# A change to a kernel

A Trainium2 kernel in Tile for eight cores. Each change is traced through the code before it is run; then its result is given, and at the end why.

## The inputs

From the reference program:

~~~python
kernel_name = 'mk_recurrent_d1_jaxref_r8_dbb3de'
_drawn_inputs = setup_float32
def setup_float32(seed: int=0):
    np.random.seed(seed)
    _w = jnp.asarray
    def _L0_attn_setup():
        import jax, jax.numpy as jnp
        import numpy as np
        D_MODEL, NUM_HEADS, D_HEAD, SEQ, BATCH = (128, 16, 64, 512, 1)
        key = jax.random.key(0)
        ks = jax.random.split(key, 5)
        scale = 1.0 / np.sqrt(D_MODEL)
        x = jax.random.normal(ks[0], (BATCH, SEQ, D_MODEL), dtype=jnp.float32)
        W_K = jax.random.normal(ks[1], (NUM_HEADS, D_HEAD, D_MODEL), dtype=jnp.float32) * scale
        W_Q = jax.random.normal(ks[2], (NUM_HEADS, D_HEAD, D_MODEL), dtype=jnp.float32) * scale
        W_V = jax.random.normal(ks[3], (NUM_HEADS, D_HEAD, D_MODEL), dtype=jnp.float32) * scale
        W_O = jax.random.normal(ks[4], (D_MODEL, NUM_HEADS * D_HEAD), dtype=jnp.float32) * scale
        return {'x': x, 'W_K': W_K, 'W_Q': W_Q, 'W_V': W_V, 'W_O': W_O}
    _L0_attn_in = _L0_attn_setup()
    def _L0_ffn_setup():
        import jax, jax.numpy as jnp
        import numpy as np
        HIDDEN = 128
        INTER = 512
        key = jax.random.key(0)
        k1, k2, k3, k4, k5 = jax.random.split(key, 5)
        hidden_states = jax.random.normal(k1, (4, 256, HIDDEN), dtype=jnp.float32)
        W1 = jax.random.normal(k2, (HIDDEN, INTER), dtype=jnp.float32) * (1.0 / np.sqrt(HIDDEN))
        b1 = jax.random.normal(k3, (INTER,), dtype=jnp.float32) * 0.02
        W2 = jax.random.normal(k4, (INTER, HIDDEN), dtype=jnp.float32) * (1.0 / np.sqrt(INTER))
        b2 = jax.random.normal(k5, (HIDDEN,), dtype=jnp.float32) * 0.02
        return {'hidden_states': hidden_states, 'W1': W1, 'b1': b1, 'W2': W2, 'b2': b2}
    _L0_ffn_in = _L0_ffn_setup()
    _d = {'L0_attn_x': _L0_attn_in['x'], 'L0_attn_W_K': _L0_attn_in['W_K'], 'L0_attn_W_Q': _L0_attn_in['W_Q'], 'L0_attn_W_V': _L0_attn_in['W_V'], 'L0_attn_W_O': _L0_attn_in['W_O'], 'L0_ffn_W1': _L0_ffn_in['W1'], 'L0_ffn_b1': _L0_ffn_in['b1'], 'L0_ffn_W2': _L0_ffn_in['W2'], 'L0_ffn_b2': _L0_ffn_in['b2']}
    _x0 = _d['L0_attn_x']
    _d['L0_attn_x'] = jax.random.normal(jax.random.fold_in(jax.random.key(0), 1), (4, 1024, 128), dtype=_x0.dtype)
    del _x0
    return _d
def setup_float32(seed=0):
    import zlib
    import numpy as np
    out = dict(_drawn_inputs(seed))
    spreads = {}
    factors = {'L0_ffn_b1': 8.0, 'L0_ffn_b2': 8.0}
    for name, (base, spread) in spreads.items():
        noise = np.random.default_rng([zlib.crc32(name.encode()), seed]).standard_normal(out[name].shape)
        drawn = base * np.exp(spread * noise) if base else spread * noise
        out[name] = jnp.asarray(drawn.astype(out[name].dtype))
    for name, factor in factors.items():
        out[name] = (out[name] * factor).astype(out[name].dtype)
    return out
def setup_inputs():
    return {k: jnp.asarray(v).astype(jnp.bfloat16) for k, v in setup_float32(0).items()}
~~~

## The kernel

This version passes the check below.

~~~python
import concourse.bass as bass
from concourse import mybir
from concourse.masks import make_identity
BF = mybir.dt.bfloat16
F32 = mybir.dt.float32
ACTF = mybir.ActivationFunctionType
ALU = mybir.AluOpType
ET = mybir.EngineType
def input_shard_spec():
    return {
        "L0_attn_x": (("core_a", "core_b"), None, None),
        "L0_attn_W_K": ("hbm", None, None),
        "L0_attn_W_Q": ("hbm", None, None),
        "L0_attn_W_V": ("hbm", None, None),
        "L0_attn_W_O": (None, "hbm"),
    }
def kernel(tc, ins, outs):
    nc = tc.nc
    x, out = ins["L0_attn_x"], outs[0]
    psum = bass.MemoryType.PSUM
    with (
        tc.tile_pool(name="const", bufs=1) as cp,
        tc.tile_pool(name="work", bufs=2) as wp,
        tc.tile_pool(name="pt", bufs=8) as ptp,
        tc.tile_pool(name="ps_s", bufs=3, space=psum) as ps_s,
        tc.tile_pool(name="ps_z", bufs=1, space=psum) as ps_z,
        tc.tile_pool(name="ps_m", bufs=1, space=psum) as ps_m,
        tc.manual_schedule(engines={ET.PE, ET.Activation, ET.DVE}),
    ):
        xs = cp.tile([128, 4, 2, 128], BF, name="xs")
        xv = x[0].rearrange("(j p t) d -> p j t d", p=128, t=2)
        nc.sync.dma_start(out=xs[:, 0], in_=xv[:, 0])
        wq = cp.tile([128, 4, 128], BF, name="wq")
        wk = cp.tile([128, 4, 128], BF, name="wk")
        wv = cp.tile([128, 4, 128], BF, name="wv")
        wo = cp.tile([128, 4, 128], BF, name="wo")
        def wview(w):
            return w[:, :, :].rearrange("n h d -> (n h) d").rearrange("(p c) d -> p c d", p=128)
        nc.gpsimd.dma_start(out=wk[:], in_=wview(ins["L0_attn_W_K"]))
        nc.sync.dma_start(out=wq[:], in_=wview(ins["L0_attn_W_Q"]))
        for j in range(1, 4):
            nc.sync.dma_start(out=xs[:, j], in_=xv[:, j])
        nc.sync.dma_start(out=wv[:], in_=wview(ins["L0_attn_W_V"]))
        w1 = cp.tile([128, 4, 128], BF, name="w1")
        nc.sync.dma_start(out=w1[:], in_=ins["L0_ffn_W1"][:, :].rearrange("h (c i) -> h c i", c=4))
        b1 = cp.tile([128, 4], BF, name="b1")
        b2 = cp.tile([128, 128], BF, name="b2")
        with nc.allow_non_contiguous_dma("small bias loads"):
            nc.sync.dma_start(out=b1[:], in_=ins["L0_ffn_b1"][:].rearrange("(c i) -> i c", c=4))
            nc.sync.dma_start(out=b2[:], in_=ins["L0_ffn_b2"][:].partition_broadcast(128))
        w2 = cp.tile([128, 4, 128], BF, name="w2")
        nc.sync.dma_start(out=w2[:], in_=ins["L0_ffn_W2"][:, :].rearrange("(c i) h -> i c h", c=4))
        nc.sync.dma_start(out=wo[:], in_=ins["L0_attn_W_O"][:, :].rearrange("d (c f) -> d c f", c=4))
        eps = cp.tile([128, 1], F32, name="eps")
        nc.vector.memset(eps[:], 1e-5)
        ident = cp.tile([128, 128], BF, name="ident")
        make_identity(nc, ident[:])
        va = cp.tile([128, 8, 8, 65], BF, name="va")
        nc.gpsimd.memset(va[:, :, :, 64:65], 1.0)
        mv = cp.tile([128, 4, 2, 2], F32, name="mv")
        std = cp.tile([128, 4, 2], F32, name="std")
        rstd = cp.tile([128, 4, 2], F32, name="rstd")
        xn = cp.tile([128, 4, 2, 128], BF, name="xn")
        xh = cp.tile([128, 4, 2, 128], F32, name="xh")
        def ln_stat(j):
            sts = []
            for t in range(2):
                st = wp.tile([128, 6], F32, name="st", bufs=8)
                nc.vector.bn_stats(out=st[:], in_=xs[:, j, t])
                sts.append(st)
            for t in range(2):
                nc.vector.bn_aggr(out=mv[:, j, t], in_=sts[t][:])
        def ln_std(a, b):
            nc.scalar.activation(std[:, a:b], mv[:, a:b, :, 1], ACTF.Sqrt, bias=eps[:])
        def ln_rstd(a, b):
            nc.vector.reciprocal(rstd[:, a:b], std[:, a:b])
        def ln_norm(j, eng):
            for t in range(2):
                eng.tensor_scalar(
                    out=xn[:, j, t], in0=xs[:, j, t], scalar1=mv[:, j, t, 0:1], scalar2=rstd[:, j, t : t + 1],
                    op0=ALU.subtract, op1=ALU.mult,
                )
        wqT = cp.tile([128, 512], BF, name="wqT")
        wkT = cp.tile([128, 512], BF, name="wkT")
        wvT = cp.tile([128, 512], BF, name="wvT")
        woT = cp.tile([128, 4, 128], BF, name="woT")
        def wtrans(src, dst, scale=1.0, engine="act", il=True):
            p = ps_s.tile([128, 4, 128], BF, name="wtp", tag="s")
            for c in range(4):
                nc.tensor.transpose(p[:, c], src[:, c], ident[:])
            d = dst.rearrange("d (p c) -> d c p", c=4) if il else dst.rearrange("d (c p) -> d c p", c=4)
            if engine == "act":
                nc.scalar.activation(d, p[:], ACTF.Copy, scale=scale)
            else:
                nc.vector.tensor_scalar(out=d, in0=p[:], scalar1=scale, scalar2=None, op0=ALU.mult)
        xnT = cp.tile([128, 1024], BF, name="xnT")
        kq = cp.tile([128, 4, 2, 1024], BF, name="kq")
        def evict(engine, dst, src):
            if engine == "act":
                nc.scalar.copy(dst, src)
            else:
                nc.vector.tensor_copy(dst, src)
        def xtrans(jj):
            p = ps_m.tile([128, 2, 128], BF, name="xtp", tag="m")
            for t in range(2):
                nc.tensor.transpose(p[:, t], xn[:, jj, t], ident[:])
            nc.vector.tensor_copy(
                xnT[:, jj * 256 : jj * 256 + 256].rearrange("d (p t) -> d t p", t=2), p[:]
            )
        def kqproj(cs, jj, engine="dve"):
            p = ps_s.tile([128, len(cs), 2, 256], F32, name="kqp", tag="s")
            cols = slice(jj * 256, jj * 256 + 256)
            for i, c in enumerate(cs):
                for k, w in enumerate((wkT, wqT)):
                    nc.tensor.matmul(p[:, i, k], w[:, c * 128 : c * 128 + 128], xnT[:, cols], start=True, stop=True)
            evict(engine, kq[:, cs[0] : cs[-1] + 1, :, cols], p[:])
        def vproj(jj, engine="dve"):
            p = ps_s.tile([128, 2, 8, 64], F32, name="vp", tag="s")
            for t in range(2):
                kt = 2 * jj + t
                nc.tensor.matmul(p[:, t].rearrange("p h e -> p (h e)"), xnT[:, kt * 128 : kt * 128 + 128], wvT[:], start=True, stop=True)
            evict(engine, va[:, 2 * jj : 2 * jj + 2, :, 0:64], p[:])
        hT = cp.tile([128, 4, 1024], BF, name="hT")
        g = cp.tile([128, 4, 2, 128], F32, name="g")
        def ffn_h(jj):
            p = ps_s.tile([128, 4, 256], F32, name="hp", tag="s")
            cols = slice(jj * 256, jj * 256 + 256)
            for k in range(4):
                nc.tensor.matmul(p[:, k], w1[:, k], xnT[:, cols], start=True, stop=True)
            for k in range(4):
                nc.vector.tensor_scalar(
                    out=hT[:, k, cols], in0=p[:, k], scalar1=b1[:, k : k + 1], scalar2=0.0,
                    op0=ALU.add, op1=ALU.max,
                )
        def ffn_y(jj):
            p = ps_m.tile([128, 2, 128], F32, name="yp", tag="m")
            for t in range(2):
                for k in range(4):
                    hv = hT[:, k, jj * 256 : jj * 256 + 256].rearrange("i (p t) -> i t p", t=2)
                    nc.tensor.matmul(p[:, t], hv[:, t], w2[:, k], start=(k == 0), stop=(k == 3))
            y = wp.tile([128, 2, 128], F32, name="y")
            nc.vector.tensor_tensor(out=y[:], in0=p[:], in1=b2[:].unsqueeze(1).to_broadcast([128, 2, 128]), op=ALU.add)
            th = wp.tile([128, 2, 128], F32, name="th")
            nc.scalar.activation(th[:], y[:], ACTF.Tanh, scale=0.5)
            yt = wp.tile([128, 2, 128], F32, name="yt")
            nc.gpsimd.tensor_tensor(out=yt[:], in0=th[:], in1=y[:], op=ALU.mult)
            nc.gpsimd.tensor_tensor(out=g[:, jj], in0=yt[:], in1=y[:], op=ALU.add)
            ydone.add(jj)
        ydone = set()
        units = []
        for jj in range(4):
            for c in range(4):
                units.append((jj, c, [2 * jj, 2 * jj + 1], True))
                for k in range(0, 2 * jj, 2):
                    units.append((jj, c, [k, k + 1], False))
        pts = {}
        def scores(u):
            jj, c, kts, diag = units[u]
            p = ps_s.tile([128, 2, 512], F32, name="sp", tag="s")
            for i, kt in enumerate(kts):
                q0 = 128 if (diag and i == 1) else 0
                n = 256 - q0
                for hh in range(2):
                    rows = slice(hh * 64, hh * 64 + 64)
                    nc.tensor.matmul(
                        p[:, hh, i * 256 : i * 256 + n],
                        kq[rows, c, 0, kt * 128 : kt * 128 + 128],
                        kq[rows, c, 1, jj * 256 + q0 : jj * 256 + 256],
                        start=(i == 0), stop=(i == 1), skip_group_check=True,
                    )
            pt = ptp.tile([128, 2, 512], BF, name="pt")
            w = 384 if diag else 512
            nc.scalar.activation(pt[:, :, 0:w], p[:, :, 0:w], ACTF.Exp, scale=0.125)
            if diag:
                v = pt[:].rearrange("p h (s q) -> p h s q", s=2)[:, :, :, 0:128]
                nc.gpsimd.affine_select(
                    out=v, in_=v, pattern=[[0, 2], [0, 2], [1, 128]], compare_op=ALU.is_ge, fill=0.0,
                    base=0, channel_multiplier=-1,
                )
            pts[u] = pt
        zps = {}
        zTs = {}
        rden = cp.tile([128, 64], F32, name="rden")
        def av(u):
            jj, c, kts, diag = units[u]
            first = diag
            last = u + 1 == len(units) or units[u + 1][3]
            if first:
                zps[jj, c] = ps_z.tile([128, 2, 2, 65], F32, name="zp", tag="z")
            z = zps[jj, c]
            pt = pts.pop(u)
            st = first
            for i, kt in enumerate(kts):
                for hh in range(2):
                    for t in range(2):
                        if diag and i == 1:
                            if t == 0:
                                continue
                            lhs = pt[:, hh, 256:384]
                        else:
                            lhs = pt[:, hh, i * 256 + t * 128 : i * 256 + t * 128 + 128]
                        nc.tensor.matmul(
                            z[:, t, hh], lhs, va[:, kt, 2 * c + hh], start=st, stop=last and i == 1,
                            skip_group_check=True,
                        )
                        st = False
            if last:
                zfin(jj, c)
        def zfin(jj, c):
            z = zps.pop((jj, c))
            r = rden[:, (jj * 4 + c) * 4 : (jj * 4 + c) * 4 + 4]
            nc.vector.reciprocal(r.rearrange("p (t h) -> p t h", t=2), z[:, :, :, 64])
            zs = wp.tile([128, 2, 2, 64], BF, name="zs", bufs=5)
            nc.vector.tensor_tensor(
                out=zs[:], in0=z[:, :, :, 0:64],
                in1=r.rearrange("p (t h) -> p t h", t=2).unsqueeze(3).to_broadcast([128, 2, 2, 64]), op=ALU.mult,
            )
            zTs[jj, c] = zs
        zTt = {}
        def ztrans(jj, c):
            zs = zTs.pop((jj, c))
            p = ps_m.tile([128, 256], BF, name="ztp", tag="m")
            for t in range(2):
                nc.tensor.transpose(p[:, t * 128 : t * 128 + 128], zs[:, t].rearrange("p h e -> p (h e)"), ident[:])
            zt = wp.tile([128, 256], BF, name="zt", bufs=8)
            nc.vector.tensor_copy(zt[:], p[:])
            zTt[jj, c] = zt
        def outproj(jj):
            last = jj == 3
            p = ps_m.tile([128, 2, 128], F32, name="op", tag="m")
            for t in range(2):
                for c in range(4):
                    zv = zTt[jj, c][:].rearrange("f (p t) -> f t p", t=2)
                    nc.tensor.matmul(p[:, t], zv[:, t], woT[:, c], start=(c == 0), stop=(c == 3))
            sg = wp.tile([128, 2, 128], F32, name="sg")
            nc.vector.tensor_tensor(out=sg[:], in0=p[:], in1=g[:, jj], op=ALU.mult)
            mine = wp.tile([128, 256], BF, name="mine", bufs=4)
            (nc.vector if last else nc.gpsimd).tensor_tensor(
                out=mine[:].rearrange("p (t d) -> p t d", t=2), in0=sg[:], in1=xh[:, jj], op=ALU.add
            )
            every = wp.tile([128, 8, 256], BF, name="every", bufs=4)
            with tc.collective(replica_groups=[list(range(8))], shared_outs=[every[:]], sems=1) as cc:
                (recv,) = cc.sems
                inc = cc.remote_dma_broadcast_einops(every[:], mine[:], remote_sem=recv, repeat="R p f -> S p R f")
                cc.wait_inc(recv, inc, acquire=[every[:]])
            ob = wp.tile([128, 4, 256], BF, name="ob", bufs=4)
            ev = every[:].rearrange("p (b h) f -> p b h f", h=2)
            ov = out[:, jj * 256 : jj * 256 + 256, :].rearrange("b (p t) d -> p b (t d)", t=2)
            hs = (slice(0, 2), slice(2, 4)) if last else (slice(0, 4),)
            for h in hs:
                (nc.vector if last else nc.gpsimd).tensor_tensor(out=ob[:, h], in0=ev[:, h, 0], in1=ev[:, h, 1], op=ALU.add)
                nc.sync.dma_start(out=ov[:, h], in_=ob[:, h])
        ln_stat(0)
        ln_std(0, 1)
        ln_stat(1)
        ln_rstd(0, 1)
        ln_norm(0, nc.vector)
        wtrans(wk, wkT[:])
        wtrans(wq, wqT[:])
        ln_stat(2)
        ln_stat(3)
        ln_std(1, 4)
        xtrans(0)
        ln_rstd(1, 4)
        kqproj([0, 1], 0)
        for j in range(1, 4):
            ln_norm(j, nc.gpsimd)
        nc.gpsimd.tensor_scalar(out=xh[:], in0=xs[:], scalar1=0.5, scalar2=0.0, op0=ALU.mult, op1=ALU.add)
        n = len(units)
        nvis = n // 2
        vis_block = [units[2 * v][0] for v in range(nvis)]
        fill = {
            0: [lambda: kqproj([2, 3], 0), lambda: xtrans(1), lambda: kqproj([0, 1], 1), lambda: kqproj([2, 3], 1)],
            1: [
                lambda: vproj(1), lambda: xtrans(2), lambda: ffn_h(0), lambda: kqproj([0, 1], 2),
                lambda: kqproj([2, 3], 2), lambda: ffn_y(0), lambda: vproj(2),
            ],
            2: [
                lambda: ffn_h(1), lambda: xtrans(3), lambda: ffn_h(2), lambda: ffn_y(1), lambda: kqproj([0, 1], 3),
                lambda: kqproj([2, 3], 3), lambda: vproj(3), lambda: ffn_y(2), lambda: ffn_h(3),
            ],
            3: [lambda: ffn_y(3)],
        }
        def take(v):
            if v >= nvis:
                return []
            jj = vis_block[v]
            left = sum(1 for w in range(v, nvis) if vis_block[w] == jj)
            k = -(-len(fill[jj]) // left)
            todo, fill[jj] = fill[jj][:k], fill[jj][k:]
            return todo
        pend_z, want = [], []
        for v in range(nvis + 1):
            if v < nvis:
                scores(2 * v)
                scores(2 * v + 1)
            if v == 0:
                wtrans(wv, wvT[:])
                vproj(0, "act")
            zdone = []
            tr = take(v)
            for i in (2 * v - 2, 2 * v - 1):
                if i >= 0:
                    av(i)
                    if i + 1 == n or units[i + 1][3]:
                        zdone.append(units[i][:2])
                if tr:
                    tr.pop(0)()
            for f in tr:
                f()
            for jc in pend_z:
                if jc == (0, 0):
                    wtrans(wo, woT[:].rearrange("p c f -> p (c f)"), scale=0.5, engine="dve", il=False)
                ztrans(*jc)
                if jc[1] == 3:
                    want.append(jc[0])
            pend_z = zdone
            while want and want[0] in ydone:
                outproj(want.pop(0))
        for jc in pend_z:
            ztrans(*jc)
            if jc[1] == 3:
                outproj(jc[0])
~~~

## The check

Each version is built for the chip and then run in the instruction-level simulator with its race detector on. The run must end, and the outputs must be finite and agree with the reference within bounds. A version can fail by a data race, a semaphore race, a deadlock, NaN or inf, wrong values, a read of memory that it has not written, or a refusal by the build. The simulator fills memory that was never written with NaN and refuses most reads of bytes that still belong to an earlier tile. Tile gives a tile its slot at its first write; tiles of one tag take their slots in the order in which the code first writes them, while other ready work may be reordered; a deadlock over slots is found when the kernel is built. The race detector takes semaphore waits and drains, with what follows from them, as order. Queue order serves between TensorE's matmuls and transposes, except in the row-tile case below; on another engine it does not order a compute instruction's write after an earlier compute instruction's read, whatever the distance. It also counts as data races, when nothing orders them, two engines on one PSUM bank and 32-partition quadrant, reads included; two matmuls from different row tiles of one tiling mode into one bank and quadrant; and two Pool instructions in which different Q7 cores both read or both write the same 16 partitions, the cores being counted from each operand's start partition. A wait on an engine's compute instruction covers its earlier compute instructions. Most reads of SBUF or PSUM bytes last written under another tensor's name are refused, padding included.

## Change 1, to the kernel above

~~~diff
--- before.py
+++ after.py
@@ -21,7 +21,7 @@
     with (
         tc.tile_pool(name="const", bufs=1) as cp,
         tc.tile_pool(name="work", bufs=2) as wp,
-        tc.tile_pool(name="pt", bufs=8) as ptp,
+        tc.tile_pool(name="pt", bufs=14) as ptp,
         tc.tile_pool(name="ps_s", bufs=3, space=psum) as ps_s,
         tc.tile_pool(name="ps_z", bufs=1, space=psum) as ps_z,
         tc.tile_pool(name="ps_m", bufs=1, space=psum) as ps_m,
@@ -29,36 +29,44 @@
     ):
         xs = cp.tile([128, 4, 2, 128], BF, name="xs")
         xv = x[0].rearrange("(j p t) d -> p j t d", p=128, t=2)
-        nc.sync.dma_start(out=xs[:, 0], in_=xv[:, 0])
         wq = cp.tile([128, 4, 128], BF, name="wq")
         wk = cp.tile([128, 4, 128], BF, name="wk")
         wv = cp.tile([128, 4, 128], BF, name="wv")
         wo = cp.tile([128, 4, 128], BF, name="wo")
-        def wview(w):
-            return w[:, :, :].rearrange("n h d -> (n h) d").rearrange("(p c) d -> p c d", p=128)
-        nc.gpsimd.dma_start(out=wk[:], in_=wview(ins["L0_attn_W_K"]))
-        nc.sync.dma_start(out=wq[:], in_=wview(ins["L0_attn_W_Q"]))
-        for j in range(1, 4):
-            nc.sync.dma_start(out=xs[:, j], in_=xv[:, j])
-        nc.sync.dma_start(out=wv[:], in_=wview(ins["L0_attn_W_V"]))
         w1 = cp.tile([128, 4, 128], BF, name="w1")
-        nc.sync.dma_start(out=w1[:], in_=ins["L0_ffn_W1"][:, :].rearrange("h (c i) -> h c i", c=4))
+        w2 = cp.tile([128, 4, 128], BF, name="w2")
         b1 = cp.tile([128, 4], BF, name="b1")
         b2 = cp.tile([128, 128], BF, name="b2")
+        def wview(name):
+            return ins[name][:, :, :].rearrange("n h d -> (n h) d").rearrange("(c p) d -> p c d", p=128)
+        wkv, wqv, wvv = wview("L0_attn_W_K"), wview("L0_attn_W_Q"), wview("L0_attn_W_V")
+        nc.sync.dma_start(out=xs[:, 0], in_=xv[:, 0])
+        nc.sync.dma_start(out=wk[:, 0], in_=wkv[:, 0])
+        nc.sync.dma_start(out=wq[:, 0], in_=wqv[:, 0])
+        nc.sync.dma_start(out=xs[:, 1], in_=xv[:, 1])
+        nc.sync.dma_start(out=wv[:, 0], in_=wvv[:, 0])
+        nc.sync.dma_start(out=xs[:, 2], in_=xv[:, 2])
+        nc.sync.dma_start(out=xs[:, 3], in_=xv[:, 3])
+        for w, v in ((wk, wkv), (wq, wqv), (wv, wvv)):
+            nc.sync.dma_start(out=w[:, 1:4], in_=v[:, 1:4])
+        nc.sync.dma_start(out=w1[:], in_=ins["L0_ffn_W1"][:, :].rearrange("h (c i) -> h c i", c=4))
         with nc.allow_non_contiguous_dma("small bias loads"):
             nc.sync.dma_start(out=b1[:], in_=ins["L0_ffn_b1"][:].rearrange("(c i) -> i c", c=4))
             nc.sync.dma_start(out=b2[:], in_=ins["L0_ffn_b2"][:].partition_broadcast(128))
-        w2 = cp.tile([128, 4, 128], BF, name="w2")
         nc.sync.dma_start(out=w2[:], in_=ins["L0_ffn_W2"][:, :].rearrange("(c i) h -> i c h", c=4))
         nc.sync.dma_start(out=wo[:], in_=ins["L0_attn_W_O"][:, :].rearrange("d (c f) -> d c f", c=4))
-        eps = cp.tile([128, 1], F32, name="eps")
-        nc.vector.memset(eps[:], 1e-5)
+        nc.scalar.preload_act_table_set("exp_and_others")
+        wz = cp.tile([128, 512], BF, name="wz")
+        nc.vector.memset(wz[:], 0.0)
         ident = cp.tile([128, 128], BF, name="ident")
         make_identity(nc, ident[:])
         va = cp.tile([128, 8, 8, 65], BF, name="va")
         nc.gpsimd.memset(va[:, :, :, 64:65], 1.0)
         mv = cp.tile([128, 4, 2, 2], F32, name="mv")
-        std = cp.tile([128, 4, 2], F32, name="std")
+        vpe = cp.tile([128, 4, 2], F32, name="vpe")
+        cst = cp.tile([128, 2, 4, 2], F32, name="cst")
+        nc.gpsimd.memset(cst[:, 0], 1e-5)
+        nc.gpsimd.memset(cst[:, 1], -0.5)
         rstd = cp.tile([128, 4, 2], F32, name="rstd")
         xn = cp.tile([128, 4, 2, 128], BF, name="xn")
         xh = cp.tile([128, 4, 2, 128], F32, name="xh")
@@ -70,36 +78,40 @@
                 sts.append(st)
             for t in range(2):
                 nc.vector.bn_aggr(out=mv[:, j, t], in_=sts[t][:])
-        def ln_std(a, b):
-            nc.scalar.activation(std[:, a:b], mv[:, a:b, :, 1], ACTF.Sqrt, bias=eps[:])
         def ln_rstd(a, b):
-            nc.vector.reciprocal(rstd[:, a:b], std[:, a:b])
+            nc.gpsimd.tensor_tensor(out=vpe[:, a:b], in0=mv[:, a:b, :, 1], in1=cst[:, 0, a:b], op=ALU.add)
+            nc.gpsimd.tensor_tensor(out=rstd[:, a:b], in0=vpe[:, a:b], in1=cst[:, 1, a:b], op=ALU.pow)
         def ln_norm(j, eng):
             for t in range(2):
                 eng.tensor_scalar(
                     out=xn[:, j, t], in0=xs[:, j, t], scalar1=mv[:, j, t, 0:1], scalar2=rstd[:, j, t : t + 1],
                     op0=ALU.subtract, op1=ALU.mult,
                 )
-        wqT = cp.tile([128, 512], BF, name="wqT")
-        wkT = cp.tile([128, 512], BF, name="wkT")
-        wvT = cp.tile([128, 512], BF, name="wvT")
+        wkT = cp.tile([128, 4, 128], BF, name="wkT")
+        wqT = cp.tile([128, 4, 128], BF, name="wqT")
+        wvT = cp.tile([128, 4, 128], BF, name="wvT")
         woT = cp.tile([128, 4, 128], BF, name="woT")
-        def wtrans(src, dst, scale=1.0, engine="act", il=True):
-            p = ps_s.tile([128, 4, 128], BF, name="wtp", tag="s")
-            for c in range(4):
-                nc.tensor.transpose(p[:, c], src[:, c], ident[:])
-            d = dst.rearrange("d (p c) -> d c p", c=4) if il else dst.rearrange("d (c p) -> d c p", c=4)
-            if engine == "act":
-                nc.scalar.activation(d, p[:], ACTF.Copy, scale=scale)
-            else:
-                nc.vector.tensor_scalar(out=d, in0=p[:], scalar1=scale, scalar2=None, op0=ALU.mult)
-        xnT = cp.tile([128, 1024], BF, name="xnT")
-        kq = cp.tile([128, 4, 2, 1024], BF, name="kq")
         def evict(engine, dst, src):
             if engine == "act":
                 nc.scalar.copy(dst, src)
             else:
                 nc.vector.tensor_copy(dst, src)
+        def wtrans(jobs):
+            n = sum(b - a for _, _, a, b, _, _ in jobs)
+            p = ps_s.tile([128, n, 128], BF, name="wtp", tag="s")
+            o = 0
+            for src, dst, a, b, scale, engine in jobs:
+                for c in range(a, b):
+                    nc.tensor.transpose(p[:, o + c - a], src[:, c], ident[:])
+                if engine == "act":
+                    nc.scalar.activation(dst[:, a:b], p[:, o : o + b - a], ACTF.Copy, scale=scale)
+                else:
+                    nc.vector.tensor_scalar(
+                        out=dst[:, a:b], in0=p[:, o : o + b - a], scalar1=scale, scalar2=None, op0=ALU.mult
+                    )
+                o += b - a
+        xnT = cp.tile([128, 1024], BF, name="xnT")
+        kq = cp.tile([128, 4, 2, 1024], BF, name="kq")
         def xtrans(jj):
             p = ps_m.tile([128, 2, 128], BF, name="xtp", tag="m")
             for t in range(2):
@@ -107,26 +119,46 @@
             nc.vector.tensor_copy(
                 xnT[:, jj * 256 : jj * 256 + 256].rearrange("d (p t) -> d t p", t=2), p[:]
             )
-        def kqproj(cs, jj, engine="dve"):
-            p = ps_s.tile([128, len(cs), 2, 256], F32, name="kqp", tag="s")
+        def kq0(jj, e1, e2):
+            p = ps_s.tile([128, 2, 256], F32, name="kq0p", tag="s")
             cols = slice(jj * 256, jj * 256 + 256)
-            for i, c in enumerate(cs):
-                for k, w in enumerate((wkT, wqT)):
-                    nc.tensor.matmul(p[:, i, k], w[:, c * 128 : c * 128 + 128], xnT[:, cols], start=True, stop=True)
-            evict(engine, kq[:, cs[0] : cs[-1] + 1, :, cols], p[:])
-        def vproj(jj, engine="dve"):
-            p = ps_s.tile([128, 2, 8, 64], F32, name="vp", tag="s")
+            for k, w in enumerate((wkT, wqT)):
+                nc.tensor.matmul(p[:, k], w[:, 0], xnT[:, cols], start=(k == 0), stop=(k == 1), skip_group_check=True)
+            if e1 == e2:
+                evict(e1, kq[:, 0, :, cols], p[:])
+            else:
+                evict(e1, kq[:, 0, 0, cols], p[:, 0])
+                evict(e2, kq[:, 0, 1, cols], p[:, 1])
+        def v0(jj, engine):
+            p = ps_m.tile([128, 2, 128], F32, name="v0p", tag="m")
             for t in range(2):
                 kt = 2 * jj + t
-                nc.tensor.matmul(p[:, t].rearrange("p h e -> p (h e)"), xnT[:, kt * 128 : kt * 128 + 128], wvT[:], start=True, stop=True)
-            evict(engine, va[:, 2 * jj : 2 * jj + 2, :, 0:64], p[:])
+                nc.tensor.matmul(
+                    p[:, t], xnT[:, kt * 128 : kt * 128 + 128], wvT[:, 0],
+                    start=(t == 0), stop=(t == 1), skip_group_check=True,
+                )
+            evict(engine, va[:, 2 * jj : 2 * jj + 2, 0:2, 0:64], p[:].rearrange("p t (h e) -> p t h e", h=2))
+        def kqproj(c, half, engine="dve"):
+            p = ps_s.tile([128, 2, 512], F32, name="kqp", tag="s")
+            cols = slice(half * 512, half * 512 + 512)
+            for k, w in enumerate((wkT, wqT)):
+                nc.tensor.matmul(p[:, k], w[:, c], xnT[:, cols], start=True, stop=True)
+            evict(engine, kq[:, c, :, cols], p[:])
+        def vproj(c, engine="dve"):
+            p = ps_s.tile([128, 8, 128], F32, name="vp", tag="s")
+            for kt in range(8):
+                nc.tensor.matmul(
+                    p[:, kt], xnT[:, kt * 128 : kt * 128 + 128], wvT[:, c],
+                    start=(kt % 4 == 0), stop=(kt % 4 == 3), skip_group_check=True,
+                )
+            evict(engine, va[:, :, 2 * c : 2 * c + 2, 0:64], p[:].rearrange("p k (h e) -> p k h e", h=2))
         hT = cp.tile([128, 4, 1024], BF, name="hT")
         g = cp.tile([128, 4, 2, 128], F32, name="g")
         def ffn_h(jj):
             p = ps_s.tile([128, 4, 256], F32, name="hp", tag="s")
             cols = slice(jj * 256, jj * 256 + 256)
             for k in range(4):
-                nc.tensor.matmul(p[:, k], w1[:, k], xnT[:, cols], start=True, stop=True)
+                nc.tensor.matmul(p[:, k], w1[:, k], xnT[:, cols], start=(k % 2 == 0), stop=(k % 2 == 1), skip_group_check=True)
             for k in range(4):
                 nc.vector.tensor_scalar(
                     out=hT[:, k, cols], in0=p[:, k], scalar1=b1[:, k : k + 1], scalar2=0.0,
@@ -145,25 +177,36 @@
             yt = wp.tile([128, 2, 128], F32, name="yt")
             nc.gpsimd.tensor_tensor(out=yt[:], in0=th[:], in1=y[:], op=ALU.mult)
             nc.gpsimd.tensor_tensor(out=g[:, jj], in0=yt[:], in1=y[:], op=ALU.add)
-            ydone.add(jj)
-        ydone = set()
         units = []
-        for jj in range(4):
-            for c in range(4):
+        for c in range(3):
+            for jj in range(4):
                 units.append((jj, c, [2 * jj, 2 * jj + 1], True))
                 for k in range(0, 2 * jj, 2):
                     units.append((jj, c, [k, k + 1], False))
+        for jj in range(4):
+            units.append((jj, 3, [2 * jj, 2 * jj + 1], True))
+        for jj in range(4):
+            for k in range(0, 2 * jj, 2):
+                units.append((jj, 3, [k, k + 1], False))
+        n = len(units)
+        avseq = []
+        for c in range(4):
+            for jj in range(4):
+                grp = [u for u in range(n) if units[u][0] == jj and units[u][1] == c]
+                grp = grp[1:] + grp[:1] if c < 3 else grp
+                for i, u in enumerate(grp):
+                    avseq.append((u, i == 0, i == len(grp) - 1))
         pts = {}
         def scores(u):
             jj, c, kts, diag = units[u]
             p = ps_s.tile([128, 2, 512], F32, name="sp", tag="s")
             for i, kt in enumerate(kts):
                 q0 = 128 if (diag and i == 1) else 0
-                n = 256 - q0
+                w = 256 - q0
                 for hh in range(2):
                     rows = slice(hh * 64, hh * 64 + 64)
                     nc.tensor.matmul(
-                        p[:, hh, i * 256 : i * 256 + n],
+                        p[:, hh, i * 256 : i * 256 + w],
                         kq[rows, c, 0, kt * 128 : kt * 128 + 128],
                         kq[rows, c, 1, jj * 256 + q0 : jj * 256 + 256],
                         start=(i == 0), stop=(i == 1), skip_group_check=True,
@@ -178,16 +221,15 @@
                     base=0, channel_multiplier=-1,
                 )
             pts[u] = pt
-        zps = {}
-        zTs = {}
-        rden = cp.tile([128, 64], F32, name="rden")
-        def av(u):
+        cur = {}
+        rden = cp.tile([128, 4, 4, 2, 2], F32, name="rden")
+        zsb = {}
+        ztb = {}
+        def av(u, first, last):
             jj, c, kts, diag = units[u]
-            first = diag
-            last = u + 1 == len(units) or units[u + 1][3]
             if first:
-                zps[jj, c] = ps_z.tile([128, 2, 2, 65], F32, name="zp", tag="z")
-            z = zps[jj, c]
+                cur["z"] = ps_z.tile([128, 2, 2, 65], F32, name="zp", tag="z")
+            z = cur["z"]
             pt = pts.pop(u)
             st = first
             for i, kt in enumerate(kts):
@@ -205,32 +247,27 @@
                         )
                         st = False
             if last:
-                zfin(jj, c)
-        def zfin(jj, c):
-            z = zps.pop((jj, c))
-            r = rden[:, (jj * 4 + c) * 4 : (jj * 4 + c) * 4 + 4]
-            nc.vector.reciprocal(r.rearrange("p (t h) -> p t h", t=2), z[:, :, :, 64])
-            zs = wp.tile([128, 2, 2, 64], BF, name="zs", bufs=5)
-            nc.vector.tensor_tensor(
-                out=zs[:], in0=z[:, :, :, 0:64],
-                in1=r.rearrange("p (t h) -> p t h", t=2).unsqueeze(3).to_broadcast([128, 2, 2, 64]), op=ALU.mult,
-            )
-            zTs[jj, c] = zs
-        zTt = {}
-        def ztrans(jj, c):
-            zs = zTs.pop((jj, c))
-            p = ps_m.tile([128, 256], BF, name="ztp", tag="m")
-            for t in range(2):
-                nc.tensor.transpose(p[:, t * 128 : t * 128 + 128], zs[:, t].rearrange("p h e -> p (h e)"), ident[:])
-            zt = wp.tile([128, 256], BF, name="zt", bufs=8)
-            nc.vector.tensor_copy(zt[:], p[:])
-            zTt[jj, c] = zt
+                if jj == 0:
+                    zsb[c] = wp.tile([128, 4, 2, 2, 64], BF, name="zs")
+                r = rden[:, c, jj]
+                nc.vector.reciprocal(r, z[:, :, :, 64])
+                nc.vector.tensor_tensor(
+                    out=zsb[c][:, jj], in0=z[:, :, :, 0:64], in1=r.unsqueeze(3).to_broadcast([128, 2, 2, 64]), op=ALU.mult
+                )
+        def ztrans(c, a, b):
+            if a == 0:
+                ztb[c] = cp.tile([128, 4, 256], BF, name=f"zt{c}")
+            p = ps_m.tile([128, b - a, 2, 128], BF, name="ztp", tag="m")
+            for jj in range(a, b):
+                for t in range(2):
+                    nc.tensor.transpose(p[:, jj - a, t], zsb[c][:, jj, t].rearrange("p h e -> p (h e)"), ident[:])
+            nc.vector.tensor_copy(ztb[c][:, a:b], p[:].rearrange("p j t q -> p j (t q)"))
         def outproj(jj):
             last = jj == 3
             p = ps_m.tile([128, 2, 128], F32, name="op", tag="m")
             for t in range(2):
                 for c in range(4):
-                    zv = zTt[jj, c][:].rearrange("f (p t) -> f t p", t=2)
+                    zv = ztb[c][:, jj].rearrange("f (p t) -> f t p", t=2)
                     nc.tensor.matmul(p[:, t], zv[:, t], woT[:, c], start=(c == 0), stop=(c == 3))
             sg = wp.tile([128, 2, 128], F32, name="sg")
             nc.vector.tensor_tensor(out=sg[:], in0=p[:], in1=g[:, jj], op=ALU.mult)
@@ -250,74 +287,76 @@
             for h in hs:
                 (nc.vector if last else nc.gpsimd).tensor_tensor(out=ob[:, h], in0=ev[:, h, 0], in1=ev[:, h, 1], op=ALU.add)
                 nc.sync.dma_start(out=ov[:, h], in_=ob[:, h])
+        warm = ps_s.tile([128, 512], F32, name="warm", tag="s")
+        for _ in range(8):
+            nc.tensor.matmul(warm[:], wz[:, 0:128], wz[:], start=True, stop=True)
         ln_stat(0)
-        ln_std(0, 1)
-        ln_stat(1)
         ln_rstd(0, 1)
         ln_norm(0, nc.vector)
-        wtrans(wk, wkT[:])
-        wtrans(wq, wqT[:])
+        wtrans([(wk, wkT, 0, 1, 1.0, "act"), (wq, wqT, 0, 1, 1.0, "act")])
+        xtrans(0)
+        ln_stat(1)
+        ln_rstd(1, 2)
+        kq0(0, "dve", "act")
+        ln_norm(1, nc.gpsimd)
         ln_stat(2)
         ln_stat(3)
-        ln_std(1, 4)
-        xtrans(0)
-        ln_rstd(1, 4)
-        kqproj([0, 1], 0)
-        for j in range(1, 4):
-            ln_norm(j, nc.gpsimd)
+        ln_rstd(2, 4)
+        ln_norm(2, nc.gpsimd)
+        ln_norm(3, nc.gpsimd)
         nc.gpsimd.tensor_scalar(out=xh[:], in0=xs[:], scalar1=0.5, scalar2=0.0, op0=ALU.mult, op1=ALU.add)
-        n = len(units)
+        pre = {
+            0: [lambda: xtrans(1), lambda: wtrans([(wv, wvT, 0, 1, 1.0, "dve")]), lambda: kq0(1, "act", "dve")],
+        }
+        fill = {
+            0: [
+                lambda: v0(0, "act"), lambda: xtrans(2), lambda: kq0(2, "act", "dve"),
+                lambda: v0(1, "dve"), lambda: xtrans(3), lambda: kq0(3, "act", "dve"),
+                lambda: v0(2, "dve"), lambda: wtrans([(wk, wkT, 1, 4, 1.0, "dve"), (wq, wqT, 1, 4, 1.0, "dve")]),
+                lambda: v0(3, "dve"), lambda: kqproj(1, 0),
+                lambda: wtrans([(wv, wvT, 1, 4, 1.0, "dve"), (wo, woT, 0, 4, 0.5, "dve")]), lambda: kqproj(1, 1),
+            ],
+            1: [lambda: vproj(1), lambda: ffn_h(0), lambda: kqproj(2, 0), lambda: ffn_h(1), lambda: kqproj(2, 1), lambda: ffn_y(0), lambda: vproj(2), lambda: ffn_y(1)],
+            2: [lambda: ffn_h(2), lambda: kqproj(3, 0), lambda: ffn_h(3), lambda: kqproj(3, 1), lambda: ffn_y(2), lambda: vproj(3), lambda: ffn_y(3)],
+            3: [],
+        }
+        sched = {
+            0: 3, 1: 3, 2: 2, 3: 2, 4: 2, 5: 2, 6: 2, 7: 2, 8: 1, 9: 1,
+        }
         nvis = n // 2
-        vis_block = [units[2 * v][0] for v in range(nvis)]
-        fill = {
-            0: [lambda: kqproj([2, 3], 0), lambda: xtrans(1), lambda: kqproj([0, 1], 1), lambda: kqproj([2, 3], 1)],
-            1: [
-                lambda: vproj(1), lambda: xtrans(2), lambda: ffn_h(0), lambda: kqproj([0, 1], 2),
-                lambda: kqproj([2, 3], 2), lambda: ffn_y(0), lambda: vproj(2),
-            ],
-            2: [
-                lambda: ffn_h(1), lambda: xtrans(3), lambda: ffn_h(2), lambda: ffn_y(1), lambda: kqproj([0, 1], 3),
-                lambda: kqproj([2, 3], 3), lambda: vproj(3), lambda: ffn_y(2), lambda: ffn_h(3),
-            ],
-            3: [lambda: ffn_y(3)],
-        }
-        def take(v):
-            if v >= nvis:
-                return []
-            jj = vis_block[v]
-            left = sum(1 for w in range(v, nvis) if vis_block[w] == jj)
-            k = -(-len(fill[jj]) // left)
-            todo, fill[jj] = fill[jj][:k], fill[jj][k:]
-            return todo
-        pend_z, want = [], []
+        ai = 0
+        zq = []
         for v in range(nvis + 1):
+            c = min(v // 5, 3)
             if v < nvis:
                 scores(2 * v)
+                if v == 0:
+                    for f in pre[0]:
+                        f()
                 scores(2 * v + 1)
-            if v == 0:
-                wtrans(wv, wvT[:])
-                vproj(0, "act")
-            zdone = []
-            tr = take(v)
-            for i in (2 * v - 2, 2 * v - 1):
-                if i >= 0:
-                    av(i)
-                    if i + 1 == n or units[i + 1][3]:
-                        zdone.append(units[i][:2])
-                if tr:
-                    tr.pop(0)()
-            for f in tr:
+            left = 5 - v % 5
+            k = sched.get(v, -(-len(fill[c]) // left))
+            todo, fill[c] = fill[c][:k], fill[c][k:]
+            q, zq = zq, []
+            if todo:
+                todo.pop(0)()
+            while ai < n and avseq[ai][0] < 2 * v:
+                u, first, last = avseq[ai]
+                av(u, first, last)
+                ai += 1
+                if todo:
+                    todo.pop(0)()
+                if last:
+                    zq.append(units[u][:2])
+            for f in todo:
                 f()
-            for jc in pend_z:
-                if jc == (0, 0):
-                    wtrans(wo, woT[:].rearrange("p c f -> p (c f)"), scale=0.5, engine="dve", il=False)
-                ztrans(*jc)
-                if jc[1] == 3:
-                    want.append(jc[0])
-            pend_z = zdone
-            while want and want[0] in ydone:
-                outproj(want.pop(0))
-        for jc in pend_z:
-            ztrans(*jc)
-            if jc[1] == 3:
-                outproj(jc[0])
+            for jj, c in q:
+                if c < 3:
+                    if jj == 3:
+                        ztrans(c, 0, 4)
+                else:
+                    ztrans(c, jj, jj + 1)
+                    outproj(jj)
+        for jj, c in zq:
+            ztrans(c, jj, jj + 1)
+            outproj(jj)
~~~

### Trace

1. The diff, hunk by hunk.
 - Pool `pt` goes from 8 to 14 slots.
 - Loads: the weight view becomes `(c p)`; chunk 0 of wk, wq and wv loads apart from `1:4`; all go through `nc.sync`.
 - `preload_act_table_set`, `wz`, `vpe` and `cst` are new; `eps`, `std` and the Sqrt go.
 - `ln_rstd` is now two Pool `tensor_tensor`, add then pow.
 - `wtrans` takes jobs; `kq0`, `v0`, `kqproj(c, half)` and `vproj(c)` are new; `ffn_h` starts only on even k.
 - Units run head-chunk first, with `avseq` as a separate order. z results go to `zsb` (tag zs, 2 slots) and `ztb` (four const tiles).
 - A `warm` PSUM tile with eight matmuls; new fill lists and `sched`.

2. Weight layout. Row `c*128+p` of a 512-row weight holds heads 2c and 2c+1, so `wkT[:, c]` has the head of hh in columns `hh*64..`. The old code put interleaved rows back to linear order and sliced `c*128`, the same columns. `scores` takes `rows = hh*64`, and `va[:, kt, 2 * c + hh]` matches `2 * c : 2 * c + 2`. `woT` keeps `[f, c, d]` and 0.5. The values agree.

3. PSUM space. Tag s: the largest tiles are sp, kqp, vp (8·128·4 = 4096 B) and hp, two banks, times 3 = 6. wtp with n = 7 takes 1792 B. Tag z is 1040 B and tag m at most 4·2·128·2 = 2048 B, one bank each. Total 8 banks.

4. Written bits. `kq0`: two 1 KiB halves in one bank, start only at k = 0. Does the second half accumulate on stale data? The Trainium skill's PSUM page says that a `first_mm` clears the bits of the whole bank over the quadrants written, and a matmul without it overwrites where they are clear. M = 128 covers every quadrant, so k = 1 overwrites. `v0` has the same form. `ffn_h`: k = 0,1 in bank 0, k = 2,3 in bank 1, starts at 0 and 2. `vproj`: 512 B per kt, four to a bank, starts at 0 and 4. All correct.

5. Two engines on one bank. `kq0(0, "dve", "act")` has DVE read `p[:, 0]` and ACT read `p[:, 1]` of one bank. Do the reads collide? Both are accesses to one tile `p`, and Tile serializes any same-bank pair of two engines within a tensor, so the second waits on the first. Issue follows program order on both, so no cycle. In `wtrans`, job 2's transposes after job 1's eviction are the same case; these bf16 transposes never accumulate, and job 1's data and job 2's are separate columns.

6. Producers before consumers, c = 0. Units: 0 = jj0; 1,2 = jj1; 3,4,5 = jj2; 6..9 = jj3. `avseq`: 0; 2,1; 4,5,3; 7,8,9,6.
 - Before the loop: xtrans(0), kq0(0). v=0: scores(0), then xtrans(1), wv chunk 0, kq0(1), scores(1); fill gives v0(0), xtrans(2), kq0(2).
 - v=1: scores 2,3 (jj2 needs kq0(2), present); v0(1) first, av(0) needs v0(0), then xtrans(3), kq0(3).
 - v=2: scores 4,5; v0(2); av 2,1 need v0(0), v0(1); wk/wq chunks 1..3 are transposed.
 - v=3: scores 6,7 need kq0(3); v0(3); av 4,5,3 need v0 up to 2; kqproj(1,0).
 - v=4: wv/wo, av 7, kqproj(1,1). 3+3+2+2+2 = 12, the whole list.

7. c = 1 and 2. v=5 scores 10,11 read chunk 1, ready. vproj(1) is first at v=5; av(10) comes at v=6. Counts 2,2,2,1,1 = 8: kqproj(2,·) at v=6,7, vproj(2) at v=8, ahead of scores 20 (v=10) and av(20) (v=11). For c = 2, ceil gives 2,2,1,1,1 = 7: kqproj(3,·) at v=10,11, vproj(3) at v=13, ahead of v=15. Each ffn_y(j) follows its ffn_h(j).

8. c = 3. Units 30..33 are diagonals, 34 = jj1, 35,36 = jj2, 37..39 = jj3; `avseq` 30; 31,34; 32,35,36; 33,37,38,39. v=16 runs 30,31; v=17 none; v=18 runs 34,32,35; v=19 runs 36,33,37; v=20 runs 38,39. `first` and `last` follow the group. ztrans(2) falls at v=16, outproj(0) at v=17, outproj(1) at 19, outproj(2) at 20, outproj(3) after the loop. All four `ztb` and every `g[:, jj]` are written by then.

9. Slots. Does the held-back order exhaust `pt`? In c < 3 the worst is around v=4: 6,7,8,9 and little more; at v=18, 32..37 are live. 14 is ample. Tag z: one group closes, with its DVE reads, before the next opens. zs: `zsb[2]` is first written at v=11, after ztrans(0) at v=6 freed its slot; `zsb[3]` at v=16, after ztrans(1) at v=11. Every release lies earlier in program order, so the in-order engines form no cycle.

10. Rotated accumulation. With the non-diagonal unit first, its hh=0, t=0 matmul starts the z bank; the other three column ranges overwrite on clear bits, and the diagonal adds. Unit i=1, t=0 is skipped as before. The softmax numerator and the ones column stay complete.

11. Warm tile. `wz` is written by a memset before the matmuls. `warm` has no reader; could a later `sp` in that slot, whose matmuls use 64-row tiles, be unordered against it? Scores wait for the evicted `kq`, whose eviction waited on later PE matmuls, and that wait covers earlier PE instructions. Closed.

12. Layernorm. `vpe`, `cst` and `rstd` are SBUF fp32, legal for Pool; all operands start at partition 0, so each Q7 core stays on its own partitions. var + 1e-5 is positive, so power −0.5 is finite and equals the old reciprocal of the square root. The Trainium skill does not say whether Pool accepts pow. Exp and Tanh both lie in `exp_and_others`, and the skill's ScalarE page puts copy in every set. `preload_act_table_set` has no operands to check.

13. Weighing. No fault appeared in order, bits, slots or values. The riskiest new access is the pair of ACT and DVE reads of one `kq0p` bank, closed by same-tensor bank serialization on `evict(e1, ...)` and `evict(e2, ...)`. What remains is the builder's acceptance of pow on Pool and of the preload call. The forecast is a pass.

Verdict before the run: it passes the check (chance of passing: 83 in 100).

### Result

The version passed the check.

## Why change 1 passed

A near version read memory that it had not written, or went out of bounds:

~~~text
concourse.bass_interp.WorkerFailure: Worker process crashed during simulation: 1 (exit code 1), 2 (exit code 1), 3 (exit code 1), 4 (exit code 1), 5 (exit code 1), 6 (exit code 1), 7 (exit code 1), 8 (exit code 1)
Worker 1 raised RuntimeError: Attempt to read data for sbuf tensor kq_161 (id: 29) accessed memory that's uninitialized
(The other workers' errors are in this exception's `raised`, and on stderr.)
~~~

From that version to this one:

~~~diff
--- before.py
+++ after.py
@@ -311,10 +311,9 @@
         fill = {
             0: [
-                lambda: v0(0, "act"), lambda: xtrans(2), lambda: v0(1, "dve"), lambda: kq0(2, "act", "dve"),
-                lambda: xtrans(3), lambda: v0(2, "dve"), lambda: kq0(3, "act", "dve"), lambda: v0(3, "dve"),
-                lambda: wtrans([(wk, wkT, 1, 4, 1.0, "dve"), (wq, wqT, 1, 4, 1.0, "dve")]),
-                lambda: kqproj(1, 0),
-                lambda: wtrans([(wv, wvT, 1, 4, 1.0, "dve"), (wo, woT, 0, 4, 0.5, "dve")]),
-                lambda: kqproj(1, 1),
+                lambda: v0(0, "act"), lambda: xtrans(2), lambda: kq0(2, "act", "dve"),
+                lambda: v0(1, "dve"), lambda: xtrans(3), lambda: kq0(3, "act", "dve"),
+                lambda: v0(2, "dve"), lambda: wtrans([(wk, wkT, 1, 4, 1.0, "dve"), (wq, wqT, 1, 4, 1.0, "dve")]),
+                lambda: v0(3, "dve"), lambda: kqproj(1, 0),
+                lambda: wtrans([(wv, wvT, 1, 4, 1.0, "dve"), (wo, woT, 0, 4, 0.5, "dve")]), lambda: kqproj(1, 1),
             ],
             1: [lambda: vproj(1), lambda: ffn_h(0), lambda: kqproj(2, 0), lambda: ffn_h(1), lambda: kqproj(2, 1), lambda: ffn_y(0), lambda: vproj(2), lambda: ffn_y(1)],
@@ -323,5 +322,5 @@
         }
         sched = {
-            0: 3, 1: 3, 2: 2, 3: 2, 4: 2,
+            0: 3, 1: 3, 2: 2, 3: 2, 4: 2, 5: 2, 6: 2, 7: 2, 8: 1, 9: 1,
         }
         nvis = n // 2
~~~

Reads of `kq` could break most easily. At v=1 `scores(2 * v + 1)` is unit 3, which is jj=2, c=0, kts [4, 5]; it reads `kq[:, 0]` columns 512 to 767, written only by `kq0(2, ...)`. In a visit both `scores` calls come before any fill job, so that job must run in visit 0. `sched` gives visit 0 three jobs: here `v0(0, "act")`, `xtrans(2)` and `kq0(2, "act", "dve")`, the third just in time.

In the near version the third job was `v0(1, "dve")`, and `kq0(2, ...)` became the first of visit 1, written after unit 3's scores. Its message, a read of `kq_161` that is "uninitialized", fits. The unit is not named there, but by elimination it is unit 3: units 0, 1 and 2 need only jj 0 and 1, which are written earlier, units 4 and 5 come at v=2, after `kq0(2, ...)`, and `kq0(3, ...)` ran at v=2 there (at v=1 here), ahead of unit 6 at v=3.

The deciding rule comes from the code's order and the message: Tile derives a read's wait for its producer only from a write that the code has already issued, so a reader written before the only producer of its bytes reads bytes that its tile has never written.

The trace in hindsight. Step 6 decided it: "jj2 needs kq0(2), present" at v=1, after counting three jobs into visit 0. Step 13 ranked the `kq0p` bank reads as riskiest and did not note that this job had no visit to spare.

Step 9 is loose in "the worst is around v=4: 6,7,8,9 and little more": four tiles are live there, while v=2, 3 and 5 hold five; its six at v=18 stand, within 14 slots.

The pass settles the doubt of steps 12 and 13 over pow on Pool and the preload call for the builder and simulator; on a chip both are not run.

To carry over. When producers are handed out from a job list by a count per visit, write down the visit in which each producer runs and compare it with the first visit that reads its output, including whether reads come before jobs within the visit.
